# Cross-attention with residual and layer norms, then top-2 mixture-of-experts feed-forward

A Trainium2 kernel in raw Bass, and a series of changes to it. Each change is traced through the code, then its result is given.

A prologue normalises the first token tiles, splits scaled weights into float16 high and low parts, and builds `kblk` and `vblk` from the context. Each engine then runs its own instruction stream over 4 batches of 8 token tiles of 128 rows, with the tensor engine issuing scores, transposes, attention-value, output and query products into PSUM while the vector, scalar and GpSimd engines subtract maxima, exponentiate, split and normalise. The attention-value products carry two extra denominator columns, whose reciprocals `rden` normalise the value columns, and the projection is added to the residual and normalised again. Gate logits are kept per tile, tokens are sorted by expert, and later blocks run the expert layers from the arena. Cross-engine order comes from explicit semaphores; in the batch loop most counts are functions of the tile number through `tiled(b, c)`.

## The inputs

The reference program's inputs, by name, type and shape:

~~~text
x: float32 [4, 1024, 512]
ctx_1024: float32 [4, 64, 512]
condB_tau: float32 [4]
fside_BxS2_0: float32 [4, 64]
L0_xcond_Wq: float32 [512, 512]
L0_xcond_bq: float32 [512]
L0_xcond_Wk: float32 [512, 512]
L0_xcond_bk: float32 [512]
L0_xcond_Wv: float32 [512, 512]
L0_xcond_bv: float32 [512]
L0_xcond_Wo: float32 [512, 512]
L0_xcond_bo: float32 [512]
L0_ffn_gate_w: float32 [8, 512]
L0_ffn_up_w: float32 [8, 512, 512]
L0_ffn_up_b: float32 [8, 512]
L0_ffn_down_w: float32 [8, 512, 512]
L0_ffn_down_b: float32 [8, 512]
L0_ffn_sh_up_w: float32 [512, 512]
L0_ffn_sh_up_b: float32 [512]
L0_ffn_sh_down_w: float32 [512, 512]
L0_ffn_sh_down_b: float32 [512]
~~~

## The kernel

This version passes the check below. Parts that the changes do not touch are left out, as marked.

~~~python
from contextlib import ExitStack
import numpy as np
import concourse.bass as bass
from concourse import mybir
F32 = mybir.dt.float32
F16 = mybir.dt.float16
BF16 = mybir.dt.bfloat16
I32 = mybir.dt.int32
ALU = mybir.AluOpType
ACT = mybir.ActivationFunctionType
AX = mybir.AxisListType
P = 128
B, S, D, H, SK = 4, 1024, 512, 16, 64
DK = D // H
KB = D // P
TOKENS = B * S
TILES = TOKENS // P
TB = S // P
PAIRS = H // 2
QUADS = H // 4
VW = 2 * DK + 2
E = 8
PLACES = E + 1
TOPK = 2
SLOTS = (TOKENS * TOPK + E * (P - 1)) // P
PADS = SLOTS - TOKENS * TOPK // P
WSCALE = 16.0
EPS = 1e-5
EARLY = 4
META = 24
ROW = D + META
XROW = 2 * D
HI, LO = 0, 1
PRODUCTS = ((HI, HI), (HI, LO), (LO, HI))
def build_program(nc, x, ctxT, tau, delta, wqT, wkT, wvT, woT, bq, bk, bv, bo,
                  gateT, ffn_w, up_b, down_b, out, stop_after=None):
    ctx = ExitStack()
    with ctx:
        def sb(name, shape, dt=F32):
            return ctx.enter_context(nc.sbuf_tensor(name, shape, dt))
        def sem(name):
            return ctx.enter_context(nc.semaphore(name))
        xrows = nc.dram_tensor("xrows", [TILES, P, XROW], F32).ap()
        sorted_rows = nc.dram_tensor("sorted_rows", [SLOTS * P, ROW], F32).ap()
        PLACE_W = 4 * KB * D // 2
        ATT0 = EARLY * PLACE_W
        FFN0 = PLACES * PLACE_W
        ARENA = 51620
# ... lines 49 to 51 left out
        def cut(tensor, key, words, dt=F32):
            a = cuts[key]
            cuts[key] = a + words
            v = tensor[:, a:a + words]
            return v if dt == F32 else v.bitcast(dt)
        def keep(words, dt=F32):
            return cut(small, "small", words, dt)
        weights = arena[:, 0:FFN0].bitcast(F16).rearrange(
            "p (e m h k n) -> p e m h k n", e=PLACES, m=2, h=2, k=KB)
        ident = keep(P // 2, F16)
        upb = keep(PLACES * KB)
        zero_row = keep(ROW)
        logits = keep(TILES * E).rearrange("p (t e) -> p t e", e=E)
        slot_place = keep(SLOTS, I32)
        pad_pos = keep(PADS, I32)
        gate = keep(2 * KB * E // 2, F16).rearrange("p (h k e) -> p h k e", h=2, k=KB)
        tau_k = keep(B)
        bq_c = keep(KB)
        bk_c = keep(KB)
        upb_raw = keep(PLACES * KB)
        stat1 = keep(2 * 6).rearrange("p (i c) -> p i c", i=2)
        mv1 = keep(2 * 2).rearrange("p (i c) -> p i c", i=2)
        rstd1 = keep(2)
        root1 = keep(2 * 2).rearrange("p (i c) -> p i c", i=2)
        root2 = keep(2).rearrange("p (i c) -> p i c", i=1)
        eps_c = keep(1)
        stat2 = keep(6)
        mv2 = keep(2)
        rstd2 = keep(1)
        rowmax = keep(2 * H).rearrange("p (i h) -> p i h", i=2)
        rden = keep(H)
        ones3 = keep(P // 2, BF16)[0:3, :]
        cuts["att"] = ATT0
        def att(words, dt=F32):
            return cut(arena, "att", words, dt)
        wq = att(KB * D, F16).rearrange("p (h k n) -> p h k n", h=2, k=KB)
        wo = att(KB * D, F16).rearrange("p (h k n) -> p h k n", h=2, k=KB)
        kblk = att(B * QUADS * 4 * SK).rearrange("p (b g n) -> p b g n", b=B, g=QUADS)
        vblk = att(B * PAIRS * VW, F16).rearrange("p (h b r n) -> p h b r n", h=2, b=B, r=PAIRS)
        delta3 = att(B * SK // 2, BF16)[0:3, :].rearrange("p (b n) -> p b n", b=B)
        bo_b = att(D)
        xT = att(2 * KB * S // 2, F16).rearrange("p (h k t) -> p h k t", h=2, k=KB)
        qT = att(2 * KB * 4 * P).rearrange("p (i k t) -> p i k t", i=2, k=KB)
        xin = att(2 * D).rearrange("p (i n) -> p i n", i=2)
        xn1 = att(2 * D).rearrange("p (i n) -> p i n", i=2)
        xhl = att(2 * D, F16).rearrange("p (i h n) -> p i h n", i=2, h=2)
        x_first = arena[:, cuts["att"]:cuts["att"] + TB * D].rearrange("p (t n) -> p t n", t=TB)
        prob = att(2 * H * SK).rearrange("p (i n) -> p i n", i=2)
        phl = att(2 * H * SK, F16).rearrange("p (i h n) -> p i h n", i=2, h=2)
        assert TB * D <= 4 * H * SK
        pT = att(H * SK, F16).rearrange("p (h r t) -> p h r t", h=2, r=PAIRS)
        xres = att(2 * D).rearrange("p (i n) -> p i n", i=2)
        att_o = att(D)
        ohl = att(D, F16).rearrange("p (h n) -> p h n", h=2)
        oT = att(D, F16).rearrange("p (h k t) -> p h k t", h=2, k=KB)
        xrow = att(2 * XROW).rearrange("p (i n) -> p i n", i=2)
        xn2 = att(D)
        nT = att(D, F16).rearrange("p (h k t) -> p h k t", h=2, k=KB)
        wstage = att(2 * D).rearrange("p (i n) -> p i n", i=2)
        assert cuts["att"] <= ARENA, cuts["att"]
        cuts["pro"] = 0
        def pro(words, dt=F32):
            return cut(arena, "pro", words, dt)
# ... lines 115 to 128 left out
        HALF = TB // 2
        FIRST = TB + 1
# ... lines 131 to 135 left out
        def ffn(words, dt=F32):
            return cut(arena, "ffn", words, dt)
        downb = ffn(PLACES * D).rearrange("p (e n) -> p e n", e=PLACES)
        NROW = 3
        RBUF = ROW + TOPK
        NSLOT = 6
# ... lines 142 to 155 left out
        def rt(a=TILES, c=E, dt=F32):
            v = cut(arena, "rt", a * c // (2 if dt == F16 else 1), dt)
            return v.rearrange("p (a c) -> p a c", a=a) if c > 1 else v
        assert cuts["ffn"] <= ARENA, cuts["ffn"]
        def parts(row):
            return row[:, 0:D].bitcast(F16).rearrange("p (h n) -> p h n", h=2)
        psum = ctx.enter_context(nc.psum_tensor("psum", [P, 8, 512], F32))
# ... lines 163 to 173 left out
        def s2(name):
            return [sem(f"{name}0"), sem(f"{name}1")]
# ... lines 176 to 210 left out
        def settled(eng):
            eng.sem_inc(passed, 1)
        def tiled(b, c):
            return b * TB + c
        def bodies(eng, n, body):
            body(0, False)
            with eng.Fori(1, n - 1) as b:
                body(b, False)
            body(n - 1, True)
        def batches(eng, batch):
            batch(0, True, False)
            with eng.Fori(1, B - 1) as b:
                batch(b, False, False)
            batch(B - 1, False, True)
        def there(first, last, t):
            return not (first and t < 0) and not (last and t >= TB)
        def transposes(eng, dst, src_hi_lo, n):
            for h in range(2):
                for k in range(n):
                    last = eng.transpose(dst[:, h, k, :], src_hi_lo[:, h, k * P:(k + 1) * P], ident)
            return last
        def split_products(eng, dst, lhs, rhs):
            n = 0
            for k in range(KB):
                for a, c in PRODUCTS:
                    last = eng.matmul(dst, lhs(a, k), rhs(c, k), start=(n == 0), stop=(n == 3 * KB - 1))
                    n += 1
            return last
        def bcast_rows(ap, n):
            return ap.rearrange("(o n) -> o n", o=1).to_broadcast([n, ap.shape[0]])
        with nc.Block() as block:
# ... lines 242 to 261 left out
                def batch(b, first, last):
                    if not first and not last:
                        load_x(b, TB + 1)
                    for t in range(TB + last):
                        if there(first, last, t + 1):
                            sp.wait_ge(x1_done, tiled(b, t))
                            sp.dma_start(xres[:, (t + 1) % 2, :],
                                         x[bass.ds(tiled(b, t + 1), 1)].rearrange("o p n -> p (o n)")
                                         ).then_inc(xres_loaded[(t + 1) % 2], 16)
                            sp.wait_ge(wst_split, tiled(b, t))
                            c = (t + 1) % TB
                            sp.dma_start(wstage[:, (t + 1) % 2, :],
                                         ffn_w[bass.ds(b + (t + 1) // TB, 1), c // KB,
                                               (c % KB) * P:(c % KB + 1) * P, :].rearrange("o p n -> p (o n)")
                                         ).then_inc(wstage_loaded[(t + 1) % 2], 16)
                        if not last and t + 2 <= TB:
                            load_x(b, TB + t + 2)
                        if there(first, last, t - 1):
                            sp.wait_ge(nlo_done, tiled(b, t))
                            sp.dma_start(xrows[bass.ds(tiled(b, t - 1), 1)].rearrange("o p n -> p (o n)"),
                                         xrow[:, (t - 1) % 2, :]).then_inc(xrow_stored[(t - 1) % 2], 16)
# ... lines 283 to 287 left out
            def _(act):
# ... lines 289 to 294 left out
                def guess_1(i, count):
                    guess(i, count, mv1[:, i, 1:2], root1, ln1_mv, ln1_log, ln1_guess)
                def guess_2(count):
                    guess(0, count, mv2[:, 1:2], root2, ln2_mv, ln2_log, ln2_guess)
# ... lines 299 to 314 left out
                def x_hi(m, count):
# ... lines 316 to 318 left out
                    src = x_first[:, m, :] if m < TB else xn1[:, m % 2, :]
                    act.activation(xhl[:, m % 2, HI, :], src, ACT.Copy).then_inc(xhi_done, 1)
                def x_turned(m, count, q_count=None):
                    act.wait_ge(xturn_done, count(1))
# ... lines 323 to 326 left out
                def q_out(q, count, s_count=None):
# ... lines 328 to 330 left out
                    act.activation(qT[:, (q // KB) % 2, q % KB, :], proj_ps, ACT.Identity,
                                   bias=bq_c[:, q % KB:q % KB + 1], scale=1.0 / WSCALE).then_inc(q_ready, 1)
                def exps(i, count, pt_count=None):
                    act.wait_ge(sub_done, count)
                    if pt_count is not None:
                        act.wait_ge(pturn_done, pt_count)
                    act.activation(phl[:, i, HI, :], prob[:, i, :], ACT.Exp)
                    act.activation(prob[:, i, :], prob[:, i, :], ACT.Exp).then_inc(exp_done, 1)
                def k_out(g):
                    act.wait_ge(k_mm, g + 1)
                    act.activation(k_f[:, g], psum[:, g % 2, 0:B * SK].rearrange("p (b n) -> p b n", b=B),
                                   ACT.Identity, bias=bk_c[:, g:g + 1]).then_inc(k_read, 1)
                x_hi(0, lambda c: 0 + c)
                x_hi(1, lambda c: 1 + c)
                act.wait_ge(small_loaded, 128)
                act.activation(gate[:, HI], gate_f, ACT.Copy, scale=WSCALE).then_inc(w_hi_ready, 1)
                act.activation(upb, upb_raw, ACT.Copy, scale=WSCALE)
                for m in range(TB):
                    if m == KB:
                        act.wait_ge(q_loaded, 16)
                        act.activation(wq[:, HI], wq_f, ACT.Copy, scale=WSCALE).then_inc(w_hi_ready, 1)
                    x_turned(m, lambda c, m=m: m + c)
                    if m + 2 < FIRST:
# ... lines 354 to 357 left out
                act.activation(wo[:, HI], wo_f, ACT.Copy, scale=WSCALE)
                act.activation(wo_f, wo_f, ACT.Copy, scale=WSCALE).then_inc(w_scaled, 1)
                for q in range(KB + 1):
                    q_out(q, q + 1)
# ... lines 362 to 366 left out
                def batch(b, first, last):
                    for t in range(TB + 2 * last):
                        if there(first, last, t):
                            act.wait_ge(pturn_done, tiled(b, t + 1))
                            act.wait_ge(att_done, tiled(b, t))
                            act.activation(pT, probT_ps, ACT.Copy).then_inc(pT_ready, 1)
                        if there(first, last, t - 2):
                            act.wait_ge(nturn_done, tiled(b, t - 1))
                            act.activation(nT, turn16_ps, ACT.Copy).then_inc(nT_ready, 1)
                        if there(first, last, t + 1):
                            exps((t + 1) % 2, tiled(b, t + 2))
                        if there(first, last, t - 1):
                            guess_2(tiled(b, t))
                        if not last:
                            x_turned(t, lambda c, t=t: tiled(b, TB + t + c), tiled(b, 4 * (t // 4) + 4))
                        if there(first, last, t):
                            act.wait_ge(wstage_loaded[t % 2], b * 64 + 16 * (t // 2 + 1))
                            w = weights[:, bass.ds(b, 1), t // KB, HI, t % KB, :].rearrange("p o n -> p (o n)")
                            act.activation(w, wstage[:, t % 2, :], ACT.Copy, scale=WSCALE).then_inc(wst_hi, 1)
                        q = t + KB + 1
                        if there(first, last, q):
                            q_out(q, tiled(b, q + 1), tiled(b, 4 * (q // KB) - 4))
                        if there(first, last, t - 1):
                            act.wait_ge(ln2_done, tiled(b, t))
                            act.activation(xrow[:, (t - 1) % 2, D:].bitcast(F16)[:, 0:D], xn2, ACT.Copy
                                           ).then_inc(nhi_done, 1)
                        if not last:
                            guess_1((t + 1) % 2, tiled(b, t + 1))
                        if there(first, last, t):
                            act.wait_ge(oturn_done, tiled(b, t + 1))
                            act.activation(oT, turn16_ps, ACT.Copy).then_inc(oT_ready, 1)
                        if there(first, last, t - 2):
                            act.wait_ge(gate_done, tiled(b, t - 1))
                            act.activation(logits[:, bass.ds(tiled(b, t - 2), 1), :].rearrange("p o e -> p (o e)"),
                                           gate_ps, ACT.Copy, scale=1.0 / WSCALE).then_inc(logits_ready, 1)
                        if not last:
                            x_hi(TB + t + 1, lambda c, t=t: tiled(b, TB + t + 1 + c))
                batches(act, batch)
            @block.gpsimd
            def _(pool):
# ... lines 407 to 412 left out
                def x_lo(m, count):
                    pool.wait_ge(xhi_done, count(1))
                    src = x_first[:, m, :] if m < TB else xn1[:, m % 2, :]
                    pool.tensor_tensor(xhl[:, m % 2, LO, :], src, xhl[:, m % 2, HI, :],
                                       ALU.subtract).then_inc(xlo_done, 1)
                def p_lo(i, count):
                    pool.wait_ge(exp_done, count)
                    pool.tensor_tensor(phl[:, i, LO, :], prob[:, i, :], phl[:, i, HI, :],
                                       ALU.subtract).then_inc(plo_done, 1)
                pool.memset(v_f, 0.0).then_inc(cleared, 1)
                pool.memset(kblk, 0.0).then_inc(cleared, 1)
                pool.wait_ge(cleared, 2)
                for m in range(FIRST):
                    x_lo(m, lambda c, m=m: m + c)
                pool.wait_ge(w_scaled, 1)
                pool.tensor_tensor(wo[:, LO], wo_f, wo[:, HI], ALU.subtract).then_inc(wo_split, 1)
                p_lo(0, 1)
                def batch(b, first, last):
                    for t in range(TB + last):
                        if there(first, last, t):
                            pool.wait_ge(xres_loaded[t % 2], b * 64 + 16 * (t // 2 + 1))
                            pool.tensor_tensor(xres[:, t % 2, :], xres[:, t % 2, :], bo_b, ALU.add
                                               ).then_inc(xres_biased, 1)
                        if there(first, last, t + 1):
                            p_lo((t + 1) % 2, tiled(b, t + 2))
                        if there(first, last, t - 1):
                            pool.wait_ge(nhi_done, tiled(b, t))
                            hl = xrow[:, (t - 1) % 2, D:].bitcast(F16)
                            pool.tensor_tensor(hl[:, D:], xn2, hl[:, 0:D], ALU.subtract).then_inc(nlo_done, 1)
                        if not last:
                            x_lo(TB + t + 1, lambda c, t=t: tiled(b, TB + t + 1 + c))
                batches(pool, batch)
            @block.vector
            def _(dve):
# ... lines 447 to 466 left out
                def norm1(m, count, tile):
# ... lines 468 to 471 left out
                    dve.tensor_scalar(xn1[:, i, :], xin[:, i, :], mv1[:, i, 0:1],
                                      rstd1[:, i:i + 1], ALU.subtract, ALU.mult).then_inc(ln1_done, 1)
                def max_sub(i, count, lo_count=None):
                    s3 = scores_ps.rearrange("p (h k) -> p h k", h=H)
                    dve.wait_ge(scores_done, count)
                    dve.tensor_reduce(rowmax[:, i, :], s3, AX.X, ALU.max).then_inc(max_done, 1)
                    dve.wait_ge(max_done, count)
                    if lo_count is not None:
                        dve.wait_ge(plo_done, lo_count)
                    dve.tensor_tensor(prob[:, i, :].rearrange("p (h k) -> p h k", h=H), s3,
                                      rowmax[:, i, :].unsqueeze(2).to_broadcast([P, H, SK]),
                                      ALU.subtract).then_inc(sub_done, 1)
                def first_tile(m):
                    return x_first[:, m, :] if m < TB else xin[:, 0, :]
# ... lines 486 to 495 left out
                guess, term, root = root0[:, 0, :], root0[:, 1, :], root0[:, 2, :]
                dve.scalar_tensor_tensor(out=term, in0=mv0[:, :, 1], scalar=EPS, in1=guess, op0=ALU.add, op1=ALU.mult
                                         ).then_inc(first_steps, 1)
                dve.wait_ge(first_steps, 1)
                dve.tensor_tensor(term, term, guess, ALU.mult).then_inc(first_steps, 1)
                dve.wait_ge(first_steps, 2)
                dve.tensor_scalar(term, term, -0.5, 1.5, ALU.mult, ALU.add).then_inc(first_steps, 1)
                dve.wait_ge(first_steps, 3)
                dve.tensor_tensor(root, term, guess, ALU.mult).then_inc(first_rstd, 1)
                dve.wait_ge(first_rstd, 1)
                for m in range(FIRST):
                    dst = x_first[:, m, :] if m < TB else xn1[:, 0, :]
                    dve.tensor_scalar(dst, first_tile(m), mv0[:, m, 0:1], root[:, m:m + 1], ALU.subtract, ALU.mult
                                      ).then_inc(ln1_done, 1)
                steps = 0
                def step(instruction):
                    nonlocal steps
                    steps += 1
                    instruction.then_inc(pro_dve, 1)
                    dve.wait_ge(pro_dve, steps)
                step(dve.memset(vblk[:, :, :, :, 2 * DK:], 0.0))
                step(dve.memset(vblk[0:SK, HI, :, :, 2 * DK], WSCALE))
                step(dve.memset(vblk[SK:P, HI, :, :, 2 * DK + 1], WSCALE))
                dve.wait_ge(small_loaded, 128)
                dve.tensor_scalar(tau_k, tau_b, float(DK) ** -0.5, None, ALU.mult).then_inc(tau_ready, 1)
                dve.wait_ge(id_ready, 1)
                step(dve.tensor_scalar(delta_f[0:3], delta_f[0:3], float(DK) ** -0.5, None, ALU.mult))
                for i in range(3):
                    step(dve.tensor_copy(delta_p[0:3], delta_f[0:3]))
                    step(dve.tensor_tensor(delta_f[0:3], delta_f[0:3], delta_p[0:3], ALU.subtract))
                    if i == 0:
                        step(dve.tensor_scalar(delta_s[0:3], delta_p[0:3], ident[0:3, 0:1], None, ALU.mult))
                    else:
                        step(dve.scalar_tensor_tensor(out=delta_s[0:3], in0=delta_p[0:3],
                                                      scalar=ident[0:3, i:i + 1], in1=delta_s[0:3],
                                                      op0=ALU.mult, op1=ALU.add))
                dve.tensor_copy(delta3.rearrange("p b n -> p (b n)"), delta_s[0:3]).then_inc(delta_ready, 1)
                dve.wait_ge(kv_loaded, 32)
                for d in range(2):
                    dve.tensor_copy(ctx_2[:, :, :, d, :], ctx_f).then_inc(ctx2_ready, 1)
                def w_lo(dst, src, hi, n):
                    dve.wait_ge(w_hi_ready, n)
                    dve.scalar_tensor_tensor(out=dst, in0=src, scalar=WSCALE, in1=hi, op0=ALU.mult, op1=ALU.subtract
                                             ).then_inc(w_split, 1)
                w_lo(gate[:, LO], gate_f, gate[:, HI], 1)
                dve.wait_ge(cleared, 2)
                dve.wait_ge(tau_ready, 1)
                for g in range(QUADS):
                    dve.wait_ge(k_read, g + 1)
                    for j in range(4):
                        r = slice(j * DK, (j + 1) * DK)
                        ins = dve.tensor_tensor(kblk[r, :, g, j * SK:(j + 1) * SK], k_f[r, g],
                                                tau_k[r, :].unsqueeze(2).to_broadcast([DK, B, SK]), ALU.mult)
                    ins.then_inc(kblk_ready, 1)
                for b in range(B):
                    if b == 2:
                        w_lo(wq[:, LO], wq_f, wq[:, HI], 2)
                    dve.wait_ge(v_mm, b + 1)
                    for j in range(2):
                        r, c = slice(j * SK, (j + 1) * SK), slice(j * DK, (j + 1) * DK)
                        ins = dve.tensor_tensor(
                            v_f[r, b, :, c], psum[r, 2 + b % 2, :].rearrange("p (r n) -> p r n", r=PAIRS)[:, :, c],
                            bv_b[r].rearrange("p (r n) -> p r n", r=PAIRS)[:, :, c], ALU.add)
                        if j == 1:
                            ins.then_inc(v_read, 1)
                    dve.wait_ge(v_read, b + 1)
                    hi, lo = vblk[:, HI, b, :, 0:2 * DK], vblk[:, LO, b, :, 0:2 * DK]
                    step(dve.tensor_scalar(hi, v_f[:, b], WSCALE, None, ALU.mult))
                    ins = dve.scalar_tensor_tensor(out=lo, in0=v_f[:, b], scalar=WSCALE, in1=hi,
                                                   op0=ALU.mult, op1=ALU.subtract)
                    ins.then_inc(vblk_ready, 1)
                dve.wait_ge(xlo_done, TB)
                max_sub(0, 1)
                def batch(b, first, last):
                    for t in range(TB + last):
                        if there(first, last, t + 1):
                            max_sub((t + 1) % 2, tiled(b, t + 2), tiled(b, t))
                        if there(first, last, t - 1):
                            i = (t - 1) % 2
                            dve.wait_ge(proj_done, tiled(b, t))
                            dve.wait_ge(xres_biased, tiled(b, t))
                            dve.wait_ge(xrow_stored[i], b * 64 + 16 * ((t - 1) // 2))
                            x1 = xrow[:, i, 0:D]
                            dve.scalar_tensor_tensor(out=x1, in0=proj_ps, scalar=1.0 / WSCALE, in1=xres[:, i, :],
                                                     op0=ALU.mult, op1=ALU.add).then_inc(x1_done, 1)
                            dve.wait_ge(x1_done, tiled(b, t))
                            dve.bn_stats(stat2, x1).then_inc(ln2_stats, 1)
                            dve.wait_ge(ln2_stats, tiled(b, t))
                            settled(dve)
                            dve.bn_aggr(mv2, stat2).then_inc(ln2_mv, 1)
                        if there(first, last, t):
                            dve.wait_ge(att_done, tiled(b, t + 1))
                            dve.reciprocal(rden.rearrange("p (r j) -> p r j", r=PAIRS),
                                           att_ps[:, :, 2 * DK:VW]).then_inc(rden_done, 1)
                            dve.wait_ge(rden_done, tiled(b, t + 1))
                            dve.tensor_tensor(att_o.rearrange("p (r j n) -> p r j n", r=PAIRS, j=2),
                                              att_ps[:, :, 0:2 * DK].rearrange("p r (j n) -> p r j n", j=2),
                                              rden.rearrange("p (r j) -> p r j", r=PAIRS).unsqueeze(3)
                                              .to_broadcast([P, PAIRS, 2, DK]), ALU.mult).then_inc(norm_done, 1)
                            dve.wait_ge(norm_done, tiled(b, t + 1))
                            dve.wait_ge(oturn_done, tiled(b, t))
                            dve.tensor_copy(ohl[:, HI, :], att_o).then_inc(ohi_done, 1)
                            dve.wait_ge(ohi_done, tiled(b, t + 1))
                            dve.tensor_tensor(ohl[:, LO, :], att_o, ohl[:, HI, :], ALU.subtract).then_inc(olo_done, 1)
                        if there(first, last, t - 1):
                            newton(rstd2, tiled(b, t), mv2[:, 1:2], root2, 0, ln2_guess, ln2_steps, ln2_rstd)
                            dve.wait_ge(ln2_rstd, tiled(b, t))
                            if not (first and t == 1):
                                dve.wait_ge(nlo_done, tiled(b, t - 1))
                            dve.tensor_scalar(xn2, x1, mv2[:, 0:1], rstd2, ALU.subtract, ALU.mult).then_inc(ln2_done, 1)
                        if not last:
                            m = TB + t + 1
                            stats1(m, tiled(b, t + 1), b * 64 + 16 * ((m - TB) // 2 + 1))
                        if there(first, last, t):
                            dve.wait_ge(wst_hi, tiled(b, t + 1))
                            w = [weights[:, bass.ds(b, 1), t // KB, h, t % KB, :].rearrange("p o n -> p (o n)")
                                 for h in range(2)]
                            dve.scalar_tensor_tensor(out=w[LO], in0=wstage[:, t % 2, :], scalar=WSCALE, in1=w[HI],
                                                     op0=ALU.mult, op1=ALU.subtract).then_inc(wst_split, 1)
                        if not last:
                            norm1(TB + t + 1, tiled(b, t + 1), tiled(b, TB + t + 1))
                batches(dve, batch)
            @block.tensor
            def _(pe):
                def scores(b, col, qi):
                    for a in range(2):
                        bank = scores_ps[:, a * 512:(a + 1) * 512]
                        for j in range(2):
                            g = 2 * a + j
                            pe.matmul(bank[:, j * 256:(j + 1) * 256], qT[:, qi, g, col:col + P],
                                      kblk[:, bass.ds(b, 1), g, :].rearrange("p o n -> p (o n)"),
                                      start=(j == 0), stop=False, skip_group_check=True)
                        last = pe.matmul(bank, ones3, delta3[:, bass.ds(b, 1), :].to_broadcast([3, PAIRS, SK]),
                                         start=False, stop=True, skip_group_check=True)
                    last.then_inc(scores_done, 1)
                def x_turn(m, count):
                    pe.wait_ge(xlo_done, count(1))
                    transposes(pe, turn16_ps, xhl[:, m % 2], KB).then_inc(xturn_done, 1)
# ... lines 634 to 640 left out
                def keys(g):
# ... lines 642 to 645 left out
                    for k in range(KB):
                        ins = pe.matmul(psum[:, g % 2, 0:B * SK], wk_f[:, k, g * P:(g + 1) * P],
                                        ctx_f[:, k].rearrange("p b n -> p (b n)"), start=(k == 0), stop=(k == KB - 1))
                    ins.then_inc(k_mm, 1)
                def values(b):
                    if b == 0:
# ... lines 652 to 655 left out
                    for k in range(KB):
                        ins = pe.matmul(psum[:, 2 + b % 2, :], ctx_2[:, k, b].rearrange("p d n -> p (d n)"),
                                        wv_f[:, k, :], start=(k == 0), stop=(k == KB - 1))
                    ins.then_inc(v_mm, 1)
                for m in range(TB):
                    if m >= 1:
                        pe.wait_ge(xT_ready, m)
                    x_turn(m, lambda c, m=m: m + c)
                    if m < KB:
                        keys(m)
                    else:
                        values(m - KB)
                pe.wait_ge(w_split, 2)
                for q in range(KB + 1):
                    pe.wait_ge(xT_ready, 4 if q < KB else TB)
                    if q >= 1:
                        pe.wait_ge(q_ready, q)
                    project_q(q)
                pe.wait_ge(q_ready, KB)
                pe.wait_ge(kblk_ready, QUADS)
                pe.wait_ge(delta_ready, 1)
                pe.wait_ge(k_read, QUADS)
                scores(0, 0, 0)
                pe.wait_ge(vblk_ready, B)
                pe.wait_ge(sub_done, 1)
                scores(0, P, 0)
                pe.wait_ge(wo_split, 1)
                def next_scores(b, first, last, c):
                    if there(first, last, c):
                        pe.wait_ge(q_ready, tiled(b, 4 * (c // 4) + 4))
                        pe.wait_ge(sub_done, tiled(b, c))
                        scores(b + c // TB, (c % 4) * P, (c // 4) % 2)
                def batch(b, first, last):
                    for t in range(TB + 2 * last):
                        if there(first, last, t):
                            pe.wait_ge(plo_done, tiled(b, t + 1))
                            pe.wait_ge(pT_ready, tiled(b, t))
                            transposes(pe, probT_ps, phl[:, t % 2], PAIRS).then_inc(pturn_done, 1)
                        if there(first, last, t - 2):
                            pe.wait_ge(nlo_done, tiled(b, t - 1))
                            pe.wait_ge(oT_ready, tiled(b, min(t, TB) if last else t))
                            hl = xrow[:, t % 2, D:].bitcast(F16).rearrange("p (h n) -> p h n", h=2)
                            transposes(pe, turn16_ps, hl, KB).then_inc(nturn_done, 1)
                        if there(first, last, t - 1):
                            pe.wait_ge(oT_ready, tiled(b, t))
                            pe.wait_ge(q_ready, tiled(b, min(t + KB + 1, TB) if last else t + KB + 1))
                            split_products(pe, proj_ps, lambda part, k: oT[:, part, k, :],
                                           lambda part, k: wo[:, part, k, :]).then_inc(proj_done, 1)
                        if there(first, last, t):
                            pe.wait_ge(pT_ready, tiled(b, t + 1))
                            pe.wait_ge(norm_done, tiled(b, t))
                            if there(first, last, t - 3):
                                pe.wait_ge(logits_ready, tiled(b, t - 2))
                            for r in range(PAIRS):
                                for n, (h, i) in enumerate(PRODUCTS):
                                    mm = pe.matmul(att_ps[:, r, 0:VW], pT[:, h, r, :],
                                                   vblk[:, i, bass.ds(b, 1), r, :].rearrange("p o n -> p (o n)"),
                                                   start=(n == 0), stop=(n == 2))
                            mm.then_inc(att_done, 1)
                        if not last:
                            if there(first, last, t - 2):
                                pe.wait_ge(nT_ready, tiled(b, t - 1))
                            elif t > 0:
                                pe.wait_ge(oT_ready, tiled(b, t))
                            x_turn(t, lambda c, t=t: tiled(b, TB + t + c))
                        if t % 4 == 3:
                            next_scores(b, first, last, t + 2)
                        q = t + KB + 1
                        if there(first, last, q):
                            pe.wait_ge(x1_done, tiled(b, t))
                            pe.wait_ge(xT_ready, tiled(b, 4 * (q // KB) + 4))
                            project_q(q)
                        if there(first, last, t):
                            pe.wait_ge(olo_done, tiled(b, t + 1))
                            if not last:
                                pe.wait_ge(xT_ready, tiled(b, TB + t + 1))
                            else:
                                pe.wait_ge(nT_ready, tiled(b, t - 1))
                            transposes(pe, turn16_ps, ohl, KB).then_inc(oturn_done, 1)
                        if there(first, last, t - 2):
                            pe.wait_ge(nT_ready, tiled(b, t - 1))
                            split_products(pe, gate_ps, lambda part, k: nT[:, part, k, :],
                                           lambda part, k: gate[:, part, k, :]).then_inc(gate_done, 1)
                        if t % 4 != 3:
                            next_scores(b, first, last, t + 2)
                batches(pe, batch)
        if stop_after == "attention":
            return
        consts2, iotas_ready, picked, prefix_done, softmax_sub, softmax_exp, routed = (
            sem("consts2"), sem("iotas_ready"), sem("picked"), sem("prefix_done"), sem("softmax_sub"),
            sem("softmax_exp"), sem("routed"))
        pads_placed, pads_scattered = sem("pads_placed"), sem("pads_scattered")
        route_step, downb_loaded = sem("route_step"), sem("downb_loaded")
        U32 = mybir.dt.uint32
        N_IOTA = SLOTS + TILES + E + PADS
        iota_i = rt(1, N_IOTA).rearrange("p a c -> p (a c)").bitcast(I32)
        iota_f = rt(1, N_IOTA).rearrange("p a c -> p (a c)")
        slot_f, thresholds, ranks_f, pad_f = (iota_f[:, 0:SLOTS], iota_f[:, SLOTS:SLOTS + TILES],
                                              iota_f[:, SLOTS + TILES:N_IOTA - PADS], iota_f[:, N_IOTA - PADS:])
        before = rt(1, P, F16).rearrange("p a c -> p (a c)")
        ones_m = rt(1, P, F16).rearrange("p a c -> p (a c)")
        picks16 = rt(dt=F16)
        shifted, prob8, masked, scratch8 = rt(), rt(), rt(), rt()
        first, second, places_f = rt(), rt(), rt()
        sums = [rt(), rt()]
        totals = rt()
# ... lines 762 to 774 left out
        def stage_sems(tag):
            names = ("turned", "eT_ready", "up_done", "biased", "silu_done", "hhi_done", "hidden_split",
                     "down_done", "bias_ready", "y_done")
            return [sem(f"{tag}_{n}") for n in names]
# ... lines 779 to 798 left out
        def split_hidden(dve, j, silu_done, hhi_done, hidden_split, count):
            dve.wait_ge(silu_done, count)
            dve.tensor_copy(hhl[:, j, HI, :], hid).then_inc(hhi_done, 1)
            dve.wait_ge(hhi_done, count)
            dve.tensor_tensor(hhl[:, j, LO, :], hid, hhl[:, j, HI, :], ALU.subtract).then_inc(hidden_split, 1)
        TI = 6
        row_loaded = [sem(f"row_loaded{i}") for i in range(NROW)]
# ... lines 806 to 813 left out
        CHUNKS = [[0, 1], [2], [3], [4, 5], [6], [7], [], []]
        NBODY2 = PLACES - EARLY
        with nc.Block() as block:
# ... lines 817 to 857 left out
            def _(act):
# ... lines 859 to 863 left out
                def silu(i, count, split_count=None):
                    act.wait_ge(biased, count)
                    if split_count is not None:
                        act.wait_ge(hidden_split, split_count)
                    act.activation(hid, pre[:, i % 2, :], ACT.Silu, scale=1.0 / WSCALE).then_inc(silu_done, 1)
                turned_out(0, 1)
                turned_out(1, 2)
# ... lines 871 to 873 left out
                def body(b, last):
                    for t in range(TI + 2 * last):
# ... lines 876 to 879 left out
                        for j in CHUNKS[t]:
# ... lines 881 to 883 left out
                            act.activation(estage[:, j % 2, :], estage[:, j % 2, :], ACT.Copy,
                                           scale=WSCALE).then_inc(est_scaled, 1)
                bodies(act, NBODY2, body)
            @block.gpsimd
            def _(pool):
# ... lines 889 to 918 left out
                def body(b, last):
                    tiles = TI + 2 * last
                    for t in range(tiles):
# ... lines 922 to 932 left out
                        for j in CHUNKS[t]:
                            pool.wait_ge(est_scaled, b * 8 + j + 1)
                            w = [weights[:, bass.ds(b + EARLY, 1), j // KB, h, j % KB, :].rearrange("p o n -> p (o n)")
                                 for h in range(2)]
                            pool.tensor_tensor(w[LO], estage[:, j % 2, :], w[HI], ALU.subtract).then_inc(est_split, 1)
                bodies(pool, NBODY2, body)
                pool.wait_ge(pads_scattered, 16 * PADS)
# ... lines 940 to 942 left out
            def _(dve):
# ... lines 944 to 952 left out
                def step(instruction):
                    nonlocal steps
                    steps += 1
                    instruction.then_inc(route_step, 1)
                    dve.wait_ge(route_step, steps)
                def over_experts(v):
                    return v.unsqueeze(2).to_broadcast([P, TILES, E])
# ... lines 960 to 963 left out
                step(dve.tensor_reduce(top, logits, AX.X, ALU.max))
                dve.tensor_tensor(shifted, logits, over_experts(top), ALU.subtract).then_inc(softmax_sub, 1)
                dve.wait_ge(softmax_exp, 1)
                step(dve.tensor_reduce(best, shifted, AX.X, ALU.add))
                step(dve.reciprocal(best, best))
                step(dve.tensor_tensor(prob8, shifted, over_experts(best), ALU.mult))
                def pick(scores, weight, one_hot):
                    step(dve.tensor_reduce(weight, scores, AX.X, ALU.max))
                    step(dve.tensor_tensor(scratch8, scores, over_experts(weight), ALU.is_equal))
# ... lines 973 to 1045 left out
                def turn(i, loaded):
                    pe.wait_ge(row_loaded[i % NROW], loaded)
                    transposes(pe, eturn16_ps[i % 2], parts(rows[:, i % NROW, :]), KB).then_inc(turned, 1)
# ... lines 1049 to 1076 left out
        BODIES = -(-SLOTS // TI)
        assert TI == NSLOT
        def slots_of(last):
            return SLOTS - (BODIES - 1) * TI if last else TI
        AHEAD = 4
        with nc.Block() as block:
            def place_of(eng, n):
                return eng.value_load(slot_place[0:1, bass.ds(n, 1)], min_val=1, max_val=E)
# ... lines 1085 to 1098 left out
            def _(act):
# ... lines 1100 to 1104 left out
                def silu(i, count, split_count=None):
                    act.wait_ge(biased, count)
                    if split_count is not None:
                        act.wait_ge(hidden_split, split_count)
                    act.activation(hid, pre[:, i % 2, :], ACT.Silu, scale=1.0 / WSCALE).then_inc(silu_done, 1)
                turned_out(0, 1)
                turned_out(1, 2)
# ... lines 1112 to 1170 left out
                def turn(i, loaded):
                    pe.wait_ge(slot_loaded[i % NSLOT], loaded)
                    transposes(pe, eturn16_ps[i % 2], parts(slots[:, i % NSLOT, :]), KB).then_inc(turned, 1)
# ... lines 1174 to 1193 left out
INPUTS = ("x", "ctxT", "tau", "delta", "wqT", "wkT", "wvT", "woT", "bq", "bk", "bv", "bo",
# ... lines 1195 to 1201 left out
    def columns(bias):
        return t(bias.reshape(-1, P).T)
# ... lines 1204 to 1217 left out
def kernel(**inputs):
# ... lines 1219 to 1222 left out
    args = [nc.dram_tensor(f"in_{k}", arrays[f"in_{k}"].shape, F32, kind="ExternalInput").ap() for k in INPUTS]
    out = nc.dram_tensor("out", (TOKENS + P, D), F32, kind="ExternalOutput").ap()
# ... lines 1225 to 1228 left out
~~~

## The check

Each version is built for the chip and then run in the instruction-level simulator with its race detector on. The run must end, and the outputs must be finite and agree with the reference within bounds. A version can fail by a data race (a PSUM bank conflict among them), a semaphore race, a deadlock, NaN or inf, wrong values, a read of memory that it has not written, or a refusal by the build. The simulator fills memory that was never written with NaN and refuses most reads of bytes that still belong to an earlier tile.

## Change 1, to the kernel above

~~~diff
--- before.py
+++ after.py
@@ -514,8 +514,8 @@
                     instruction.then_inc(pro_dve, 1)
                     dve.wait_ge(pro_dve, steps)
                 step(dve.memset(vblk[:, :, :, :, 2 * DK:], 0.0))
-                step(dve.memset(vblk[0:SK, HI, :, :, 2 * DK], WSCALE))
-                step(dve.memset(vblk[SK:P, HI, :, :, 2 * DK + 1], WSCALE))
+                step(dve.memset(vblk[0:SK, 0, :, :, 2 * DK], 1.0))
+                step(dve.memset(vblk[SK:P, 0, :, :, 2 * DK + 1], 1.0))
                 dve.wait_ge(small_loaded, 128)
                 dve.tensor_scalar(tau_k, tau_b, float(DK) ** -0.5, None, ALU.mult).then_inc(tau_ready, 1)
                 dve.wait_ge(id_ready, 1)
~~~

The change writes 1.0 instead of `WSCALE` into the two denominator columns of part 0 of `vblk`, and names that part 0 rather than `HI`. Two things are to be checked: whether the denominator columns of `vblk` carry the same scale as the value columns that `rden` normalises, and whether the `1.0 / WSCALE` applied to `proj_ps` removes every scale factor left in the product of `oT` and `wo`.

`HI` is 0, so the two memsets still address the same part. The value columns come from `step(dve.tensor_scalar(hi, v_f[:, b], WSCALE, None, ALU.mult))` and its remainder in `lo`, so they hold 16 times `v_f`. The denominator columns now hold 1.0. In `att_ps` the value columns are therefore 16 times the weighted sum, while columns `2 * DK:VW` are the plain sum of the probabilities. `rden` is the reciprocal of that plain sum, and `att_o` comes out 16 times the attention average. The two scales differ.

`ohl` and `oT` carry that 16 onward. `wo[:, HI]` is copied with `scale=WSCALE`, and `wo[:, LO]` is the remainder of the equally scaled `wo_f`, so `wo` adds another 16. `proj_ps` is 256 times the projection, and `scalar=1.0 / WSCALE` removes only one factor of 16. `x1` then adds a 16-fold projection to an unscaled `xres`. The second layer norm cannot divide that out, because only one addend is enlarged, so the rows stored to `xrows` and all that follows are wrong.

Verdict: it gives wrong values.

Result: the version gave wrong values.

~~~text
output 0 (4, 1024, 512): relative error 7.139e+00 (under 2e-2 is asked for); farthest at (2, 874, 491): 48.473915100097656 for 4.2318339347839355
~~~

## Change 2, to the kernel above

~~~diff
--- before.py
+++ after.py
@@ -87,7 +87,7 @@
         wq = att(KB * D, F16).rearrange("p (h k n) -> p h k n", h=2, k=KB)
         wo = att(KB * D, F16).rearrange("p (h k n) -> p h k n", h=2, k=KB)
         kblk = att(B * QUADS * 4 * SK).rearrange("p (b g n) -> p b g n", b=B, g=QUADS)
-        vblk = att(B * PAIRS * VW, F16).rearrange("p (h b r n) -> p h b r n", h=2, b=B, r=PAIRS)
+        vblk = att(3 * B * PAIRS * VW // 2, BF16).rearrange("p (s b r n) -> p s b r n", s=3, b=B, r=PAIRS)
         delta3 = att(B * SK // 2, BF16)[0:3, :].rearrange("p (b n) -> p b n", b=B)
         bo_b = att(D)
         xT = att(2 * KB * S // 2, F16).rearrange("p (h k t) -> p h k t", h=2, k=KB)
@@ -514,8 +514,8 @@
                     instruction.then_inc(pro_dve, 1)
                     dve.wait_ge(pro_dve, steps)
                 step(dve.memset(vblk[:, :, :, :, 2 * DK:], 0.0))
-                step(dve.memset(vblk[0:SK, HI, :, :, 2 * DK], WSCALE))
-                step(dve.memset(vblk[SK:P, HI, :, :, 2 * DK + 1], WSCALE))
+                step(dve.memset(vblk[0:SK, 0, :, :, 2 * DK], 1.0))
+                step(dve.memset(vblk[SK:P, 0, :, :, 2 * DK + 1], 1.0))
                 dve.wait_ge(small_loaded, 128)
                 dve.tensor_scalar(tau_k, tau_b, float(DK) ** -0.5, None, ALU.mult).then_inc(tau_ready, 1)
                 dve.wait_ge(id_ready, 1)
@@ -559,10 +559,11 @@
                         if j == 1:
                             ins.then_inc(v_read, 1)
                     dve.wait_ge(v_read, b + 1)
-                    hi, lo = vblk[:, HI, b, :, 0:2 * DK], vblk[:, LO, b, :, 0:2 * DK]
-                    step(dve.tensor_scalar(hi, v_f[:, b], WSCALE, None, ALU.mult))
-                    ins = dve.scalar_tensor_tensor(out=lo, in0=v_f[:, b], scalar=WSCALE, in1=hi,
-                                                   op0=ALU.mult, op1=ALU.subtract)
+                    for i in range(3):
+                        ins = dve.tensor_copy(vblk[:, i, b, :, 0:2 * DK], v_f[:, b])
+                        if i < 2:
+                            step(ins)
+                            step(dve.tensor_tensor(v_f[:, b], v_f[:, b], vblk[:, i, b, :, 0:2 * DK], ALU.subtract))
                     ins.then_inc(vblk_ready, 1)
                 dve.wait_ge(xlo_done, TB)
                 max_sub(0, 1)
@@ -680,11 +681,6 @@
                 pe.wait_ge(sub_done, 1)
                 scores(0, P, 0)
                 pe.wait_ge(wo_split, 1)
-                def next_scores(b, first, last, c):
-                    if there(first, last, c):
-                        pe.wait_ge(q_ready, tiled(b, 4 * (c // 4) + 4))
-                        pe.wait_ge(sub_done, tiled(b, c))
-                        scores(b + c // TB, (c % 4) * P, (c // 4) % 2)
                 def batch(b, first, last):
                     for t in range(TB + 2 * last):
                         if there(first, last, t):
@@ -718,8 +714,6 @@
                             elif t > 0:
                                 pe.wait_ge(oT_ready, tiled(b, t))
                             x_turn(t, lambda c, t=t: tiled(b, TB + t + c))
-                        if t % 4 == 3:
-                            next_scores(b, first, last, t + 2)
                         q = t + KB + 1
                         if there(first, last, q):
                             pe.wait_ge(x1_done, tiled(b, t))
@@ -736,8 +730,11 @@
                             pe.wait_ge(nT_ready, tiled(b, t - 1))
                             split_products(pe, gate_ps, lambda part, k: nT[:, part, k, :],
                                            lambda part, k: gate[:, part, k, :]).then_inc(gate_done, 1)
-                        if t % 4 != 3:
-                            next_scores(b, first, last, t + 2)
+                        c = t + 2
+                        if there(first, last, c):
+                            pe.wait_ge(q_ready, tiled(b, 4 * (c // 4) + 4))
+                            pe.wait_ge(sub_done, tiled(b, c))
+                            scores(b + c // TB, (c % 4) * P, (c // 4) % 2)
                 batches(pe, batch)
         if stop_after == "attention":
             return
~~~

The change makes `vblk` three unscaled bfloat16 parts with denominator columns of 1.0, and issues every `scores` call of the batch loop at the end of its tile step. Two things are to be checked: whether the parts of `vblk` that `PRODUCTS` selects represent `v_f` within the bounds, and whether the waits before `project_q` and the `ohl` transposes can be met before the `scores` for `t + 2` when `t % 4 == 3`.

`PRODUCTS` selects parts 0 and 1. Part 0 is `v_f` rounded to bfloat16, `v_f` is reduced by it, and part 1 rounds that rest; `step` waits between these writes. With 8 significant bits each, the pair misses `v_f` by at most 2^-16 of its value, about 1.5e-5, near the 165 ULP that the Trainium skill (ScalarE: Activation LUTs) measures for `exp`. Part 2 is written and unread. The larger `vblk` moves the end of the last cut, `wstage`, to 51424, inside `ARENA`. Values and denominators are both unscaled, so `1.0 / WSCALE` still removes exactly the factor in `wo`.

Before step t of batch b, up to step 6 in the last batch, two prologue `scores` and one per earlier step make `tiled(b, t + 2)`. In step t, `max_sub` asks for that count, so `x1_done`, `xT_ready` and `olo_done` follow from it and from work issued earlier in the step. `q_out` is passed `s_count` 4 at t = 3 and 8 at t = 7, below the 5 and 9 already issued. The next step's `max_sub` is the first wait that needs the moved call. At t = 3 that call reads slot 1 of `qT` while query 8 fills slot 0; at t = 7 they swap. No circle forms.

Verdict: it passes the check.

Result: the version passed the check.

## Change 3, on top of change 2

~~~diff
--- before.py
+++ after.py
@@ -681,6 +681,11 @@
                 pe.wait_ge(sub_done, 1)
                 scores(0, P, 0)
                 pe.wait_ge(wo_split, 1)
+                def next_scores(b, first, last, c):
+                    if there(first, last, c):
+                        pe.wait_ge(q_ready, tiled(b, 4 * (c // 4) + 4))
+                        pe.wait_ge(sub_done, tiled(b, c))
+                        scores(b + c // TB, (c % 4) * P, (c // 4) % 2)
                 def batch(b, first, last):
                     for t in range(TB + 2 * last):
                         if there(first, last, t):
@@ -703,10 +708,12 @@
                             if there(first, last, t - 3):
                                 pe.wait_ge(logits_ready, tiled(b, t - 2))
                             for r in range(PAIRS):
-                                for n, (h, i) in enumerate(PRODUCTS):
+                                n = 0
+                                for h, i in ((HI, 0), (HI, 1), (HI, 2), (LO, 0), (LO, 1), (LO, 2)):
                                     mm = pe.matmul(att_ps[:, r, 0:VW], pT[:, h, r, :],
                                                    vblk[:, i, bass.ds(b, 1), r, :].rearrange("p o n -> p (o n)"),
-                                                   start=(n == 0), stop=(n == 2))
+                                                   start=(n == 0), stop=(n == 5))
+                                    n += 1
                             mm.then_inc(att_done, 1)
                         if not last:
                             if there(first, last, t - 2):
~~~

The change defines `next_scores` again and replaces the three attention-value products with six, pairing both parts of `pT` with all three parts of `vblk`. Two things are to be checked: whether every column of part 2 of `vblk` is written with the right value before the tensor engine reads it, and whether each `att_ps` group starts only at its first product and stops at its sixth.

Columns 64 and 65 of all three parts are zeroed by `step(dve.memset(vblk[:, :, :, :, 2 * DK:], 0.0))`; only part 0 then receives 1.0. Columns 0 to 63 of part 2 come from the third `tensor_copy`, after two stepped subtractions from `v_f[:, b]`, so they hold what parts 0 and 1 leave over. That copy raises `vblk_ready`, once per b, 4 in all, and `pe.wait_ge(vblk_ready, B)` stands before `batches`. Part 2 is complete and right when read. Both parts of `pT` meet the 1.0 of part 0 once, so the denominator is the full probability sum.

`n = 0` stands inside the loop over `r`, and `n += 1` follows each matmul, so n runs 0 to 5. `start` holds at 0 only and `stop` at 5. The Trainium skill (PSUM) says a first matmul clears written bits, not data; matmuls run in program order, so pair r's six are summed before pair r + 1 clears. `mm` remains the last matmul and raises `att_done`. No line calls the new `next_scores`; the inline block still issues `scores`.

Verdict: it passes the check.

Result: the version passed the check.

## Change 4, to the kernel above

~~~diff
--- before.py
+++ after.py
@@ -87,7 +87,7 @@
         wq = att(KB * D, F16).rearrange("p (h k n) -> p h k n", h=2, k=KB)
         wo = att(KB * D, F16).rearrange("p (h k n) -> p h k n", h=2, k=KB)
         kblk = att(B * QUADS * 4 * SK).rearrange("p (b g n) -> p b g n", b=B, g=QUADS)
-        vblk = att(B * PAIRS * VW, F16).rearrange("p (h b r n) -> p h b r n", h=2, b=B, r=PAIRS)
+        vblk = att(3 * B * PAIRS * VW // 2, BF16).rearrange("p (s b r n) -> p s b r n", s=3, b=B, r=PAIRS)
         delta3 = att(B * SK // 2, BF16)[0:3, :].rearrange("p (b n) -> p b n", b=B)
         bo_b = att(D)
         xT = att(2 * KB * S // 2, F16).rearrange("p (h k t) -> p h k t", h=2, k=KB)
~~~

The change allocates `vblk` as three bfloat16 parts instead of two float16 parts, leaving the code that writes and reads it as it was. Two things are to be checked: whether the cuts that follow the larger `vblk` still end within `ARENA`, and whether parts `HI` and `LO`, rounded to bfloat16, represent `v_f` times `WSCALE` closely enough for the products with `pT`.

`att` starts at `ATT0`, 4 x 4096 = 16384 words. `vblk` was `B * PAIRS * VW` = 4 x 8 x 66 = 2112 words and becomes 3 x 2112 // 2 = 3168, which is 6336 bfloat16 elements, exactly three parts. The cuts through `wstage` ended at 50368; all cuts after `vblk` move up by 1056 words and end at 51424. `ARENA` is 51620, so the assertion holds, and each later view takes its place from `cuts["att"]`.

`hi` is now `v_f` times 16 rounded to 8 significant bits, and `lo` rounds the remainder computed from that rounded `hi`. Together they miss the product by at most 2^-16 of its value, about 1.5e-5. The denominators hold `WSCALE`, 16.0, which is exact in bfloat16, so value and denominator columns keep one scale and `rden` cancels it. `PRODUCTS` indexes `vblk` only with `HI` and `LO`, 0 and 1. Part 2, whose value columns nobody writes, is never read, so its unwritten bytes reach no matmul. The dropped low-low product is at most about 2^-19 of the whole.

Verdict: it passes the check.

Result: the version passed the check.
